# Bias terms of the LSTM and GRU seeded into PSUM by ScalarE over pre-opened banks, with the matching reorder of TensorE work

A Trainium2 kernel in raw Bass, reviewed for correctness before it was run.

## The reference

~~~python
import numpy as np
import jax
import jax.numpy as jnp
def _softmax(x, axis=-1):
    return jax.nn.softmax(x, axis=axis)
def _gelu(x):
    return jax.nn.gelu(x, approximate=True)
def _silu(x):
    return jax.nn.silu(x)
def _sigmoid(x):
    return jax.nn.sigmoid(x)
def _layernorm(x, axis=-1, eps=1e-05):
    m = jnp.mean(x, axis=axis, keepdims=True)
    v = jnp.var(x, axis=axis, keepdims=True)
    return (x - m) / jnp.sqrt(v + eps)
def _scatter_add(tgt, idx, src, axis=0):
    return tgt.at[idx].add(src)
def _segment_sum(src, seg, n):
    return jax.ops.segment_sum(src, seg, n)
kernel_name = 'mk_cond_resid_d2_seqx_r8_6e0e97'
def setup_inputs(seed: int=0):
    np.random.seed(seed)
    _w = jnp.asarray
    def _rec_inputs():
        import jax
        import jax.numpy as jnp
        _rk = jax.random.key(seed)
        x = -0.000125 + 0.9999 * jax.random.normal(jax.random.fold_in(_rk, 1), (32, 32, 128), jnp.float32)
        _lenS = 32 - jax.random.randint(jax.random.fold_in(_rk, 7), (32,), 0, max(1, 32 // 4) + 1, jnp.int32)
        _lenS2 = 32 - jax.random.randint(jax.random.fold_in(_rk, 8), (32,), 0, max(1, 32 // 4) + 1, jnp.int32)
        cond_1024 = -0.00493535 + 1.00056 * jax.random.normal(jax.random.fold_in(_rk, 11), (32, 128), jnp.float32)
        return (x, cond_1024)
    x, cond_1024 = _rec_inputs()
    def _L0_cond_setup():
        import jax, jax.numpy as jnp
        import numpy as np
        import math
        N, T, D, H = (64, 64, 128, 128)
        key = jax.random.key(seed)
        k1, k2, k3, k4 = jax.random.split(key, 4)
        x = jax.random.normal(k1, (N, T, D), dtype=jnp.float32)
        h0 = jax.random.normal(k2, (N, H), dtype=jnp.float32)
        Wx = jax.random.normal(k3, (D, 4 * H), dtype=jnp.float32) / math.sqrt(D)
        Wh = jax.random.normal(k4, (H, 4 * H), dtype=jnp.float32) / math.sqrt(H)
        b = jnp.zeros((4 * H,), dtype=jnp.float32)
        return {'x': x, 'h0': h0, 'Wx': Wx, 'Wh': Wh, 'b': b}
    _L0_cond_all = _L0_cond_setup()
    _L0_cond_in = {k: v for k, v in _L0_cond_all.items() if k in ('Wx', 'Wh', 'b')}
    del _L0_cond_all
    def _L1_cond_setup():
        import jax, jax.numpy as jnp
        import numpy as np
        B, T, D_IN, V_IN, E = (64, 128, 128, 128, 128)
        key = jax.random.key(seed)
        ks = jax.random.split(key, 16)
        s = 0.01
        return {'video': jax.random.normal(ks[0], (B, V_IN), jnp.float32), 'seq': jax.random.normal(ks[1], (B, T, D_IN), jnp.float32), 'W_z': jax.random.normal(ks[2], (D_IN, E), jnp.float32) * s, 'U_z': jax.random.normal(ks[3], (E, E), jnp.float32) * s, 'C_z': jax.random.normal(ks[4], (V_IN, E), jnp.float32) * s, 'b_z': jnp.zeros((E,), jnp.float32), 'W_r': jax.random.normal(ks[5], (D_IN, E), jnp.float32) * s, 'U_r': jax.random.normal(ks[6], (E, E), jnp.float32) * s, 'C_r': jax.random.normal(ks[7], (V_IN, E), jnp.float32) * s, 'b_r': jnp.zeros((E,), jnp.float32), 'W': jax.random.normal(ks[8], (D_IN, E), jnp.float32) * s, 'U': jax.random.normal(ks[9], (E, E), jnp.float32) * s, 'C': jax.random.normal(ks[10], (V_IN, E), jnp.float32) * s, 'b': jnp.zeros((E,), jnp.float32)}
    _L1_cond_all = _L1_cond_setup()
    _L1_cond_in = {k: v for k, v in _L1_cond_all.items() if k in ('W_z', 'U_z', 'C_z', 'b_z', 'W_r', 'U_r', 'C_r', 'b_r', 'W', 'U', 'C', 'b')}
    del _L1_cond_all
    return {'x': x, 'cond_1024': cond_1024, 'L0_cond_Wx': _L0_cond_in['Wx'], 'L0_cond_Wh': _L0_cond_in['Wh'], 'L0_cond_b': _L0_cond_in['b'], 'L1_cond_W_z': _L1_cond_in['W_z'], 'L1_cond_U_z': _L1_cond_in['U_z'], 'L1_cond_C_z': _L1_cond_in['C_z'], 'L1_cond_b_z': _L1_cond_in['b_z'], 'L1_cond_W_r': _L1_cond_in['W_r'], 'L1_cond_U_r': _L1_cond_in['U_r'], 'L1_cond_C_r': _L1_cond_in['C_r'], 'L1_cond_b_r': _L1_cond_in['b_r'], 'L1_cond_W': _L1_cond_in['W'], 'L1_cond_U': _L1_cond_in['U'], 'L1_cond_C': _L1_cond_in['C'], 'L1_cond_b': _L1_cond_in['b']}
def reference(x, cond_1024, L0_cond_Wx, L0_cond_Wh, L0_cond_b, L1_cond_W_z, L1_cond_U_z, L1_cond_C_z, L1_cond_b_z, L1_cond_W_r, L1_cond_U_r, L1_cond_C_r, L1_cond_b_r, L1_cond_W, L1_cond_U, L1_cond_C, L1_cond_b):
    import jax
    import jax.numpy as jnp
    def _L0_cond_ref(x, h0, Wx, Wh, b):
        import jax, jax.numpy as jnp
        import numpy as np
        import math
        N, T, D, H = (64, 64, 128, 128)
        Hdim = h0.shape[1]
        xW = jnp.einsum('ntd,dg->ntg', x, Wx) + b
        def step(carry, xw_t):
            prev_h, prev_c = carry
            a = xw_t + prev_h @ Wh
            i = jax.nn.sigmoid(a[:, :Hdim])
            f = jax.nn.sigmoid(a[:, Hdim:2 * Hdim])
            o = jax.nn.sigmoid(a[:, 2 * Hdim:3 * Hdim])
            g = jnp.tanh(a[:, 3 * Hdim:])
            next_c = f * prev_c + i * g
            next_h = o * jnp.tanh(next_c)
            return ((next_h, next_c), next_h)
        c0 = jnp.zeros_like(h0)
        _, hs = jax.lax.scan(step, (h0, c0), jnp.swapaxes(xW, 0, 1))
        return jnp.swapaxes(hs, 0, 1)
    def _L1_cond_ref(video, seq, W_z, U_z, C_z, b_z, W_r, U_r, C_r, b_r, W, U, C, b):
        import jax, jax.numpy as jnp
        import numpy as np
        B, T, D_IN, V_IN, E = (64, 128, 128, 128, 128)
        vz = video @ C_z + b_z
        vr = video @ C_r + b_r
        vh = video @ C + b
        xz = jnp.einsum('btd,de->bte', seq, W_z)
        xr = jnp.einsum('btd,de->bte', seq, W_r)
        xh = jnp.einsum('btd,de->bte', seq, W)
        def step(h, xs):
            xzt, xrt, xht = xs
            z = jax.nn.sigmoid(xzt + h @ U_z + vz)
            r = jax.nn.sigmoid(xrt + h @ U_r + vr)
            hh = jnp.tanh(xht + r * h @ U + vh)
            h_new = (1.0 - z) * h + z * hh
            return (h_new, h_new)
        h0 = jnp.zeros((seq.shape[0], U.shape[0]), seq.dtype)
        xs = (jnp.swapaxes(xz, 0, 1), jnp.swapaxes(xr, 0, 1), jnp.swapaxes(xh, 0, 1))
        _, out_t = jax.lax.scan(step, h0, xs)
        return jnp.swapaxes(out_t, 0, 1)
    x = x + _L0_cond_ref(x, cond_1024, L0_cond_Wx, L0_cond_Wh, L0_cond_b)
    x = x + _L1_cond_ref(cond_1024, x, L1_cond_W_z, L1_cond_U_z, L1_cond_C_z, L1_cond_b_z, L1_cond_W_r, L1_cond_U_r, L1_cond_C_r, L1_cond_b_r, L1_cond_W, L1_cond_U, L1_cond_C, L1_cond_b)
    return x
_drawn_inputs = setup_inputs
def setup_inputs(seed=0):
    import zlib
    import numpy as np
    out = dict(_drawn_inputs(seed))
    spreads = {'L0_cond_b': (0.0, 0.1),
     'L1_cond_b_z': (0.0, 2.0),
     'L1_cond_b_r': (0.0, 2.0),
     'L1_cond_b': (0.0, 0.1)}
    factors = {'L1_cond_W_z': 8.0,
     'L1_cond_U_z': 64.0,
     'L1_cond_C_z': 8.0,
     'L1_cond_W_r': 31.05,
     'L1_cond_U_r': 200.0,
     'L1_cond_C_r': 21.71,
     'L1_cond_U': 7.479}
    for name, (base, spread) in spreads.items():
        noise = np.random.default_rng([zlib.crc32(name.encode()), seed]).standard_normal(out[name].shape)
        drawn = base * np.exp(spread * noise) if base else spread * noise
        out[name] = jnp.asarray(drawn.astype(out[name].dtype))
    for name, factor in factors.items():
        out[name] = (out[name] * factor).astype(out[name].dtype)
    return out
~~~

## The kernel before

This version passed the check below.

~~~python
import concourse.bass as bass
from concourse import mybir
from contextlib import ExitStack
F32 = mybir.dt.float32
BF16 = mybir.dt.bfloat16
F16 = mybir.dt.float16
ALU = mybir.AluOpType
ACT = mybir.ActivationFunctionType
def lstm_then_gru_residual(nc, x, cond, Wx, Wh, b, W_z, U_z, C_z, b_z, W_r, U_r, C_r, b_r, W, U, C, b_h, out):
    N, T, D = x.shape
    P = 128
    assert D == P and Wx.shape[1] == 4 * P and T % 4 == 0 and 4 * N == P
    NG = 4
    L = NG * N
    TG = P // N
    Q = T // TG
    NP = T // 2
    LAG = 3
    EARLY = (2, 2, 1)
    STEADY = 128
    BUSY = 10
    x_groups = x.rearrange("b (q t) d -> q t b d", t=TG)
    out_groups = out.rearrange("b (q t) d -> q t b d", t=TG)
    ctx = ExitStack()
    with ctx:
        def sb(name, shape, dt=F32):
            return ctx.enter_context(nc.sbuf_tensor(name, shape, dt))
        def bank(name):
            return ctx.enter_context(nc.psum_tensor(name, [P, 512], F32))
        def sem(name):
            return ctx.enter_context(nc.semaphore(name))
        ident = sb("ident", [P, P])
        ident16 = sb("ident16", [P, P], BF16)
        x_rows = sb("x_rows", [P, Q, D])
        cond_rows = sb("cond_rows", [N, D])
        X2 = sb("X2", [P, T * N])
        condT = sb("condT", [P, N])
        Wx_raw = sb("Wx_raw", [P, NG * P])
        Wh_raw = sb("Wh_raw", [P, NG * P])
        Wx_s = sb("Wx_s", [P, NG * P])
        condT_half = sb("condT_half", [P, N])
        Wh_part = sb("Wh_part", [P, 3, NG * P], BF16)
        Wh_left = sb("Wh_left", [P, 1, NG * P])
        gW_raw = sb("gW_raw", [P, 3, P])
        gU_raw = sb("gU_raw", [P, 3, P])
        gC = sb("gC", [P, 3, P])
        gW = sb("gW", [P, 3, P])
        gU = sb("gU", [P, 3, P])
        gb = sb("gb", [P, 3])
        V = sb("V", [P, 3, N])
        V_left = sb("V_left", [P, 3 * N])
        V_part = sb("V_part", [P, 3, 3, N], BF16)
        b_rows = sb("b_rows", [96, P])
        b_left = sb("b_left", [96, P])
        b_part = sb("b_part", [96, 3, P], BF16)
        b_stat = sb("b_stat", [96, P], BF16)
        pick32 = sb("pick32", [96, NG])
        pick = sb("pick", [96, TG, NG, N], BF16)
        gates = sb("gates", [P, 2, 5 * N])
        vu = sb("vu", [P, 2, 2 * N])
        th = sb("th", [P, 2, N])
        H = sb("H", [P, 4 * N])
        H_part = sb("H_part", [P, 2, 2, N], F16)
        X1 = sb("X1", [P, 4 * N])
        G = sb("G", [P, 4 * N])
        tr = sb("tr", [P, 2, N])
        tz = sb("tz", [P, 2, N])
        hh = sb("hh", [P, 2, N])
        RH = sb("RH", [P, 2, N])
        An = sb("An", [P, 2, N])
        Pz = sb("Pz", [P, 2, N])
        Y = sb("Y", [P, 4 * N])
        y_rows = sb("y_rows", [P, D])
        warm = sb("warm", [P, 1])
        busy = sb("busy", [P, P], BF16)
        lstm_ps = [bank("lstm_ps0"), bank("lstm_ps1")]
        rh_ps = [bank("rh_ps0"), bank("rh_ps1")]
        z_ps = [bank("z_ps0"), bank("z_ps1")]
        xT_ps = [rh_ps[0], z_ps[0], z_ps[1]]
        idle_ps = bank("idle_ps")
        XT_GROUPS = [(0, 1), (1, 4), (4, 8)]
        y_ps = bank("y_ps")
        cond_ps = y_ps
        x0_in = sem("x0_in")
        x_in = sem("x_in")
        cond_in = sem("cond_in")
        wx_in = sem("wx_in")
        wh_in = sem("wh_in")
        b_in = sem("b_in")
        gw_in = sem("gw_in")
        gu_in = sem("gu_in")
        gc_in = sem("gc_in")
        gb_in = sem("gb_in")
        ident_zero = sem("ident_zero")
        ident_ready = sem("ident_ready")
        ident16_ready = sem("ident16_ready")
        b_zero = sem("b_zero")
        pick_step = sem("pick_step")
        pick_ready = sem("pick_ready")
        xT_ready = sem("xT_ready")
        condT_ps_ready = sem("condT_ps_ready")
        x2_ready = sem("x2_ready")
        condT_ready = sem("condT_ready")
        wx_ready = sem("wx_ready")
        wh_step = sem("wh_step")
        wh_left_ready = sem("wh_left_ready")
        wh_ready = sem("wh_ready")
        b_step = sem("b_step")
        b_ready = sem("b_ready")
        gw_ready = sem("gw_ready")
        gu_ready = sem("gu_ready")
        v_ps_ready = sem("v_ps_ready")
        v_step = sem("v_step")
        v_ready = sem("v_ready")
        warm_zero = sem("warm_zero")
        busy_zero = sem("busy_zero")
        c_ready = sem("c_ready")
        h_hi_ready = sem("h_hi_ready")
        h_ready = sem("h_ready")
        h_lo_ready = sem("h_lo_ready")
        g_ready = sem("g_ready")
        lstm_pre = sem("lstm_pre")
        gates_ready = sem("gates_ready")
        vu_ready = sem("vu_ready")
        th_ready = sem("th_ready")
        r_pre = sem("r_pre")
        z_pre = sem("z_pre")
        r_ready = sem("r_ready")
        z_ready = sem("z_ready")
        rh_ready = sem("rh_ready")
        hh_pre = sem("hh_pre")
        hh_ready = sem("hh_ready")
        pz_ready = sem("pz_ready")
        x1_ready = sem("x1_ready")
        x1_used = sem("x1_used")
        y_ready = sem("y_ready")
        yT_ready = sem("yT_ready")
        y_rows_ready = sem("y_rows_ready")
        out_done = sem("out_done")
        block = ctx.enter_context(nc.Block())
        def r_cols(g):
            return rh_ps[g // 2 % 2][:, g % 2 * 2 * N:g % 2 * 2 * N + N]
        def hh_cols(g):
            return rh_ps[g // 2 % 2][:, g % 2 * 2 * N + N:g % 2 * 2 * N + 2 * N]
        def z_cols(g):
            return z_ps[g // 2 % 2][:, g % 2 * N:g % 2 * N + N]
        def split(engine, on, whole, left, part, step, base):
            on.tensor_copy(part(0), whole).then_inc(step, 1)
            engine.wait_ge(step, base + 1)
            on.tensor_tensor(left, whole, part(0), ALU.subtract).then_inc(step, 1)
            engine.wait_ge(step, base + 2)
            on.tensor_copy(part(1), left).then_inc(step, 1)
            engine.wait_ge(step, base + 3)
            on.tensor_tensor(part(2), left, part(1), ALU.subtract).then_inc(step, 1)
            engine.wait_ge(step, base + 4)
        def run_slots(slot):
            for t in range(T + LAG):
                slot(t)
        @block.sync
        def _(sp):
            sp.dma_start(x_rows[:, 0, :], x_groups[0]).then_inc(x0_in, 16)
            sp.wait_ge(b_zero, 1)
            for k in range(3):
                sp.dma_start(b_rows[32 * k:32 * k + NG, :], b.rearrange("(g d) -> g d", g=NG)).then_inc(b_in, 16)
            sp.dma_start(Wh_raw[:, :], Wh).then_inc(wh_in, 16)
            for j in range(TG):
                sp.dma_start(x_rows[j * N:(j + 1) * N, 1:Q, :],
                             x.rearrange("b (q t) d -> t b q d", t=TG)[j, :, 1:Q, :]).then_inc(x_in, 16)
            for j, w in enumerate((C_r, C_z, C)):
                sp.dma_start(gC[:, j, :], w).then_inc(gc_in, 16)
            for j, w in enumerate((b_r, b_z, b_h)):
                sp.dma_start(gb[:, j:j + 1], w.rearrange("(d a) -> d a", a=1)).then_inc(gb_in, 16)
            for j, w in enumerate((W_r, W_z, W)):
                sp.dma_start(gW_raw[:, j, :], w).then_inc(gw_in, 16)
            for j, w in enumerate((U_r, U_z, U)):
                sp.dma_start(gU_raw[:, j, :], w).then_inc(gu_in, 16)
            with sp.Fori(0, Q) as q:
                sp.wait_ge(y_rows_ready, q + 1)
                sp.dma_start(out_groups[bass.ds(q, 1)], y_rows[:, :]).then_inc(out_done, 16)
            sp.wait_ge(out_done, 16 * Q)
        @block.gpsimd
        def _(pool):
            nc.gpsimd.memset(ident[:, :], 0.0).then_inc(ident_zero, 1)
            pool.wait_ge(ident_zero, 1)
            nc.gpsimd.affine_select(out=ident[:, :], in_=ident[:, :], compare_op=ALU.not_equal, fill=1.0,
                                    base=0, pattern=[[-1, P]], channel_multiplier=1).then_inc(ident_ready, 1)
            nc.gpsimd.memset(pick32[:, :], 0.0).then_inc(pick_step, 1)
            for k in range(3):
                pool.wait_ge(pick_step, k + 1)
                nc.gpsimd.affine_select(out=pick32[:, :], in_=pick32[:, :], compare_op=ALU.not_equal,
                                        fill=1.0, base=-32 * k, pattern=[[-1, NG]],
                                        channel_multiplier=1).then_inc(pick_step, 1)
            pool.wait_ge(pick_step, 4)
            for g in range(NG):
                nc.gpsimd.tensor_scalar(pick[:, :, g, :], pick32[:, g:g + 1].rearrange("p (a b) -> p a b", a=1)
                                        .to_broadcast([96, TG, N]), 0.5 if g < 3 else 1.0, None,
                                        ALU.mult).then_inc(pick_ready, 1)
            pool.wait_ge(v_ready, 3)
            split(pool, nc.gpsimd, V[:, :, :].rearrange("p g n -> p (g n)"), V_left[:, :],
                  lambda k: V_part[:, k, :, :].rearrange("p g n -> p (g n)"), v_step, 0)
            def slot(t):
                if t % 2 == 0 and 2 <= t <= T:
                    p = t // 2 - 1
                    pool.wait_ge(h_ready, 2 * p + 2)
                    if p == 0:
                        pool.wait_ge(x2_ready, 3)
                    if p >= 2:
                        pool.wait_ge(x1_used, p - 1)
                        pool.wait_ge(y_ready, p - 1)
                    c = 2 * p % 4 * N
                    nc.gpsimd.tensor_tensor(X1[:, c:c + 2 * N], X2[:, p * 2 * N:(p + 1) * 2 * N],
                                            H[:, c:c + 2 * N], ALU.add).then_inc(x1_ready, 1)
                if t % 2 == 0 and t >= 4:
                    p = t // 2 - 2
                    pool.wait_ge(g_ready, 2 * p + 3)
                    if p % 2 == 0 and p >= 2:
                        pool.wait_ge(yT_ready, p // 2)
                    c = 2 * p % 4 * N
                    nc.gpsimd.tensor_tensor(Y[:, c:c + 2 * N], X1[:, c:c + 2 * N], G[:, c:c + 2 * N],
                                            ALU.add).then_inc(y_ready, 1)
            run_slots(slot)
        @block.scalar
        def _(act):
            act.dma_start(Wx_raw[:, :], Wx).then_inc(wx_in, 16)
            act.dma_start(cond_rows[:, :], cond).then_inc(cond_in, 16)
            act.wait_ge(warm_zero, 1)
            nc.scalar.activation(warm[:, :], warm[:, :], ACT.Tanh)
            act.wait_ge(condT_ps_ready, 1)
            nc.scalar.mul(condT_half[:, :], cond_ps[:, 0:N], 0.5).then_inc(condT_ready, 1)
            nc.scalar.copy(condT[:, :], cond_ps[:, 0:N]).then_inc(condT_ready, 1)
            def x2_copy(i):
                a, e = XT_GROUPS[i]
                act.wait_ge(xT_ready, i + 1)
                nc.scalar.mul(X2[:, a * P:e * P], xT_ps[i][:, 0:(e - a) * P], 2.0).then_inc(x2_ready, 1)
            x2_copy(0)
            def wh_part(k, src, scale_ifo, scale_g):
                nc.scalar.mul(Wh_part[:, k, 0:3 * P], src[:, 0:3 * P], scale_ifo).then_inc(wh_step, 1)
                nc.scalar.mul(Wh_part[:, k, 3 * P:], src[:, 3 * P:], scale_g).then_inc(wh_step, 1)
            act.wait_ge(wh_in, 16)
            wh_part(0, Wh_raw, 0.25, 0.5)
            act.wait_ge(wh_left_ready, 2)
            wh_part(1, Wh_left[:, 0, :], 1.0, 1.0)
            def slot(t):
                g = t - LAG
                if t < T:
                    act.wait_ge(lstm_pre, t + 1)
                    nc.scalar.activation(gates[:, t % 2, 0:L], lstm_ps[t // TG % 2][:, t % TG * L:(t % TG + 1) * L],
                                         ACT.Tanh).then_inc(gates_ready, 1)
                if g >= 0:
                    act.wait_ge(r_pre, g + 1)
                    nc.scalar.activation(tr[:, g % 2, :], r_cols(g), ACT.Tanh).then_inc(r_ready, 1)
                    act.wait_ge(z_pre, g + 1)
                    nc.scalar.activation(tz[:, g % 2, :], z_cols(g), ACT.Tanh).then_inc(z_ready, 1)
                if t < T:
                    act.wait_ge(c_ready, t + 2)
                    nc.scalar.activation(th[:, t % 2, :], gates[:, (t + 1) % 2, L:L + N], ACT.Tanh,
                                         scale=0.5).then_inc(th_ready, 1)
                if g >= 0:
                    act.wait_ge(hh_pre, g + 1)
                    nc.scalar.activation(hh[:, g % 2, :], hh_cols(g), ACT.Tanh).then_inc(hh_ready, 1)
                if t < 2:
                    x2_copy(t + 1)
                if t == 1:
                    act.wait_ge(gw_in, 48)
                    nc.scalar.mul(gW[:, 0:2, :], gW_raw[:, 0:2, :], 0.25).then_inc(gw_ready, 1)
                    nc.scalar.mul(gW[:, 2, :], gW_raw[:, 2, :], 0.5).then_inc(gw_ready, 1)
            run_slots(slot)
        @block.vector
        def _(dve):
            nc.vector.memset(busy[:, :], 0.0).then_inc(busy_zero, 1)
            nc.vector.memset(b_rows[:, :], 0.0).then_inc(b_zero, 1)
            nc.vector.memset(warm[:, :], 0.0).then_inc(warm_zero, 1)
            nc.vector.memset(gates[:, 0, L:L + N], 0.0).then_inc(c_ready, 1)
            nc.vector.memset(G[:, 3 * N:4 * N], 0.0).then_inc(g_ready, 1)
            dve.wait_ge(ident_ready, 1)
            nc.vector.tensor_copy(ident16[:, :], ident[:, :]).then_inc(ident16_ready, 1)
            def lstm_weights(dst, raw, arrived, ready):
                dve.wait_ge(arrived, 16)
                nc.vector.tensor_scalar(dst[:, 0:3 * P], raw[:, 0:3 * P], 0.25, None, ALU.mult).then_inc(ready, 1)
                nc.vector.tensor_scalar(dst[:, 3 * P:], raw[:, 3 * P:], 0.5, None, ALU.mult).then_inc(ready, 1)
            lstm_weights(Wx_s, Wx_raw, wx_in, wx_ready)
            dve.wait_ge(b_in, 48)
            split(dve, nc.vector, b_rows[:, :], b_left[:, :], lambda k: b_part[:, k, :], b_step, 0)
            for k in range(3):
                nc.vector.tensor_copy(b_stat[32 * k:32 * k + 32, :],
                                      b_part[32 * k:32 * k + 32, k, :]).then_inc(b_ready, 1)
            def wh_split():
                dve.wait_ge(wh_step, 2)
                for c, e, f in ((0, 3 * P, 0.25), (3 * P, 4 * P, 0.5)):
                    nc.vector.scalar_tensor_tensor(out=Wh_left[:, 0, c:e], in0=Wh_raw[:, c:e], scalar=f,
                                                   in1=Wh_part[:, 0, c:e], op0=ALU.mult,
                                                   op1=ALU.subtract).then_inc(wh_left_ready, 1)
                dve.wait_ge(wh_step, 4)
                nc.vector.tensor_tensor(Wh_part[:, 2, :], Wh_left[:, 0, :], Wh_part[:, 1, :],
                                        ALU.subtract).then_inc(wh_ready, 1)
            wh_split()
            def v_setup():
                dve.wait_ge(gb_in, 48)
                dve.wait_ge(v_ps_ready, 1)
                for g in range(3):
                    nc.vector.tensor_scalar(V[:, g, :], cond_ps[:, 128 + g * N:128 + (g + 1) * N],
                                            gb[:, g:g + 1], 0.5 if g < 2 else 1.0,
                                            ALU.add, ALU.mult).then_inc(v_ready, 1)
            def stt(out_, in0, scalar, in1, op0, op1):
                return nc.vector.scalar_tensor_tensor(out=out_, in0=in0, scalar=scalar, in1=in1, op0=op0, op1=op1)
            def slot(t):
                g = t - LAG
                b_, gb_ = t % 2, g % 2
                hc, gc, gp = t % 4 * N, g % 4 * N, (g - 1) % 4 * N
                if t < T:
                    if t == 0:
                        dve.wait_ge(c_ready, 1)
                    dve.wait_ge(gates_ready, t + 1)
                    stt(vu[:, b_, :], gates[:, b_, 0:2 * N], 1.0, gates[:, b_, 3 * N:5 * N],
                        ALU.add, ALU.mult).then_inc(vu_ready, 1)
                if g >= 0:
                    dve.wait_ge(r_ready, g + 1)
                    stt(RH[:, gb_, :], tr[:, gb_, :], 1.0, G[:, gp:gp + N], ALU.add, ALU.mult).then_inc(rh_ready, 1)
                if t < T:
                    dve.wait_ge(vu_ready, t + 1)
                    stt(gates[:, 1 - b_, L:L + N], vu[:, b_, N:2 * N], 0.5, vu[:, b_, 0:N],
                        ALU.mult, ALU.add).then_inc(c_ready, 1)
                if g >= 0:
                    dve.wait_ge(z_ready, g + 1)
                    stt(An[:, gb_, :], tz[:, gb_, :], -1.0, G[:, gp:gp + N], ALU.add, ALU.mult)
                if t < T:
                    dve.wait_ge(th_ready, t + 1)
                    stt(H_part[:, b_, 0, :], gates[:, b_, 2 * N:3 * N], 1.0, th[:, b_, :],
                        ALU.add, ALU.mult).then_inc(h_hi_ready, 1)
                    stt(H[:, hc:hc + N], gates[:, b_, 2 * N:3 * N], 1.0, th[:, b_, :],
                        ALU.add, ALU.mult).then_inc(h_ready, 1)
                if g >= 0:
                    dve.wait_ge(hh_ready, g + 1)
                    stt(Pz[:, gb_, :], tz[:, gb_, :], 1.0, hh[:, gb_, :], ALU.add, ALU.mult).then_inc(pz_ready, 1)
                if t < T - 1:
                    dve.wait_ge(h_ready, t + 1)
                    nc.vector.tensor_tensor(H_part[:, b_, 1, :], H[:, hc:hc + N], H_part[:, b_, 0, :],
                                            ALU.subtract).then_inc(h_lo_ready, 1)
                if g >= 0:
                    dve.wait_ge(pz_ready, g + 1)
                    stt(G[:, gc:gc + N], An[:, gb_, :], -0.5, Pz[:, gb_, :], ALU.mult, ALU.add).then_inc(g_ready, 1)
                if t == 0:
                    v_setup()
                if t == 1:
                    dve.wait_ge(gu_in, 48)
                    nc.vector.tensor_scalar(gU[:, :, :], gU_raw[:, :, :], 0.25, None, ALU.mult).then_inc(gu_ready, 1)
                if t % TG == 3 and t >= 7:
                    y_out(t // TG - 1)
            def y_out(q):
                dve.wait_ge(yT_ready, q + 1)
                if q >= 1:
                    dve.wait_ge(out_done, 16 * q)
                nc.vector.tensor_scalar(y_rows[:, :], y_ps[:, 0:P], 0.5, None, ALU.mult).then_inc(y_rows_ready, 1)
            run_slots(slot)
            y_out(Q - 1)
        @block.tensor
        def _(pe):
            def mm(out_, lhsT, rhs, start=False):
                return nc.tensor.matmul(out_, lhsT, rhs, start=start, stop=False, skip_group_check=True)
            def x_transpose(i):
                a, e = XT_GROUPS[i]
                pe.wait_ge(x0_in if i == 0 else x_in, 16 if i == 0 else 16 * TG)
                for q in range(a, e):
                    last = nc.tensor.transpose(xT_ps[i][:, (q - a) * P:(q - a + 1) * P], x_rows[:, q, :], ident[:, :])
                last.then_inc(xT_ready, 1)
            def lstm_bias(k):
                mm(lstm_ps[k % 2][:, :], b_stat[:, :], pick[:, :, :, :].rearrange("p t g n -> p (t g n)"),
                   start=(k > 0))
            def gate_cols(k, g):
                return lstm_ps[k % 2][:, :].rearrange("p (t w) -> p t w", t=TG)[:, :, g * N:(g + 1) * N]
            def lstm_x(k, g, start=False):
                mm(gate_cols(k, g), Wx_s[:, g * P:(g + 1) * P], X2[:, k * P:(k + 1) * P], start)
            def gru_const(p):
                for k in range(3):
                    mm(z_ps[p % 2][:, 0:2 * N], ident16[:, :], V_part[:, k, 1:2, :].to_broadcast([P, 2, N]),
                       start=(k == 0))
                for k in range(3):
                    for j in range(2):
                        mm(rh_ps[p % 2][:, j * 2 * N:(j + 1) * 2 * N], ident16[:, :],
                           V_part[:, k, 0:3:2, :], start=(k == 0 and j == 0))
            def gru_x(p, j):
                a = 2 * p % 4 * N
                if j == 1:
                    dst = z_ps[p % 2][:, 0:2 * N]
                else:
                    dst = rh_ps[p % 2][:, 0:4 * N].rearrange("p (t w) -> p t w", t=2)[:, :, j // 2 * N:(j // 2 + 1) * N]
                return mm(dst, gW[:, j, :], X1[:, a:a + 2 * N])
            def keep_busy(n, cols=512):
                for _ in range(n):
                    nc.tensor.matmul(idle_ps[:, 0:cols], busy[:, :], busy[:, 0:1].to_broadcast([P, cols]),
                                     start=True, stop=True, skip_group_check=True)
            pe.wait_ge(busy_zero, 1)
            keep_busy(BUSY)
            pe.wait_ge(ident_ready, 1)
            pe.wait_ge(cond_in, 16)
            nc.tensor.transpose(cond_ps[:, 0:N], cond_rows[:, :], ident[0:N, 0:N]).then_inc(condT_ps_ready, 1)
            x_transpose(0)
            keep_busy(2)
            pe.wait_ge(wx_ready, 2)
            pe.wait_ge(x2_ready, 1)
            for g in range(NG):
                lstm_x(0, g, start=(g == 0))
            pe.wait_ge(b_ready, 3)
            pe.wait_ge(pick_ready, NG)
            pe.wait_ge(condT_ready, 2)
            pe.wait_ge(wh_in, 16)
            def recurrent(t, g, part, hpart):
                return mm(gate_cols(t // TG, g)[:, t % TG, :], Wh_part[:, part, g * P:(g + 1) * P],
                          H_part[:, (t - 1) % 2, hpart, :])
            def slot(t):
                k, s_ = t // TG, t % TG
                g = t - LAG
                if t == 0:
                    lstm_bias(0)
                    for gate in range(NG):
                        last = mm(gate_cols(0, gate)[:, 0, :], Wh_raw[:, gate * P:(gate + 1) * P],
                                  condT[:, :] if gate == 3 else condT_half[:, :])
                    last.then_inc(lstm_pre, 1)
                elif t < T:
                    if t == 1:
                        pe.wait_ge(wh_step, 4)
                        pe.wait_ge(wh_ready, 1)
                    pe.wait_ge(h_hi_ready, t)
                    for gate in range(NG):
                        for part in range(3):
                            recurrent(t, gate, part, 0)
                    pe.wait_ge(h_lo_ready, t)
                    for gate in range(NG):
                        for part in range(2):
                            last = recurrent(t, gate, part, 1)
                    last.then_inc(lstm_pre, 1)
                if t == 0:
                    x_transpose(1)
                    pe.wait_ge(gc_in, 48)
                    for j in range(3):
                        last = nc.tensor.matmul(cond_ps[:, 128 + j * N:128 + (j + 1) * N], gC[:, j, :], condT[:, :],
                                                start=(j == 0), stop=True, skip_group_check=True)
                    last.then_inc(v_ps_ready, 1)
                if t == 1:
                    x_transpose(2)
                if t < LAG:
                    keep_busy(EARLY[t])
                if g >= 0:
                    gp = (g - 1) % 4 * N
                    if g == 0:
                        pe.wait_ge(gu_ready, 1)
                    pe.wait_ge(g_ready, g + 1)
                    mm(r_cols(g), gU[:, 0, :], G[:, gp:gp + N]).then_inc(r_pre, 1)
                    mm(z_cols(g), gU[:, 1, :], G[:, gp:gp + N]).then_inc(z_pre, 1)
                even = t % 2 == 0 and 2 <= t <= T
                if even:
                    p = t // 2 - 1
                    if p == 0:
                        pe.wait_ge(ident16_ready, 1)
                        pe.wait_ge(v_step, 4)
                        pe.wait_ge(x2_ready, 3)
                        gru_const(0)
                        pe.wait_ge(gw_ready, 2)
                    pe.wait_ge(x1_ready, p + 1)
                    gru_x(p, 0)
                if t % 2 == 1 and 3 <= t < T:
                    p = t // 2
                    if p >= 2:
                        pe.wait_ge(hh_ready, 2 * p - 2)
                        pe.wait_ge(z_ready, 2 * p - 2)
                    gru_const(p)
                if g >= 0:
                    pe.wait_ge(rh_ready, g + 1)
                    mm(hh_cols(g), gU[:, 2, :], RH[:, g % 2, :]).then_inc(hh_pre, 1)
                    keep_busy(1, STEADY)
                if even:
                    gru_x(p, 1)
                    gru_x(p, 2).then_inc(x1_used, 1)
                if k + 1 < Q:
                    if s_ == 0:
                        if k >= 1:
                            pe.wait_ge(gates_ready, TG * k)
                        lstm_bias(k + 1)
                    if t == 1:
                        pe.wait_ge(x2_ready, 2)
                    if s_ % 2 == 1:
                        lstm_x(k + 1, s_ - 1)
                        lstm_x(k + 1, s_)
                if s_ == 3 and t >= 7:
                    y_transpose(k - 1)
            def y_transpose(q):
                pe.wait_ge(y_ready, 2 * q + 2)
                if q >= 1:
                    pe.wait_ge(y_rows_ready, q)
                nc.tensor.transpose(y_ps[:, 0:P], Y[:, :], ident[:, :]).then_inc(yT_ready, 1)
            run_slots(slot)
            y_transpose(Q - 1)
_INS = ['x', 'cond_1024', 'L0_cond_Wx', 'L0_cond_Wh', 'L0_cond_b',
        'L1_cond_W_z', 'L1_cond_U_z', 'L1_cond_C_z', 'L1_cond_b_z',
        'L1_cond_W_r', 'L1_cond_U_r', 'L1_cond_C_r', 'L1_cond_b_r',
        'L1_cond_W', 'L1_cond_U', 'L1_cond_C', 'L1_cond_b']
def kernel(**inputs):
    import numpy as _np
    import concourse.bacc as _bacc
    from concourse import mybir as _mybir
    from concourse.bass_utils import run_bass_kernel_spmd as _run
    nc = _bacc.Bacc("TRN2", target_bir_lowering=False, num_devices=1)
    arrays, args = {}, []
    for name in _INS:
        a = _np.ascontiguousarray(inputs[name])
        arrays[f"in_{name}_dram"] = a
        args.append(nc.dram_tensor(f"in_{name}_dram", a.shape, _mybir.dt.from_np(a.dtype), kind="ExternalInput").ap())
    args.append(nc.dram_tensor("out_0_dram", inputs["x"].shape, _mybir.dt.float32, kind="ExternalOutput").ap())
    lstm_then_gru_residual(nc, *args)
    r = _run(nc, [arrays], core_ids=[0])
    return r.results[0]["out_0_dram"]
~~~

## The change

The change removes the bias matmuls and the three-way bf16 splits that fed them. Each accumulation bank is opened once by a zero matmul with `start=True`, which sets its written-bits. ScalarE then copies the fp32 bias (`b_wide`, `V_rh`, `V_z`) into the bank before each group, and every real matmul accumulates onto it with `start=False`. This takes work off TensorE and GpSimd, moves the input projections ahead of the candidate matmul, and retunes the filler matmuls.

~~~diff
--- before.py
+++ after.py
@@ -15,11 +15,11 @@
     TG = P // N
     Q = T // TG
     NP = T // 2
     LAG = 3
-    EARLY = (2, 2, 1)
-    STEADY = 128
-    BUSY = 10
+    TAIL = 512
+    FILL = 128
+    BUSY = 8
     x_groups = x.rearrange("b (q t) d -> q t b d", t=TG)
     out_groups = out.rearrange("b (q t) d -> q t b d", t=TG)
     ctx = ExitStack()
     with ctx:
@@ -29,9 +29,8 @@
             return ctx.enter_context(nc.psum_tensor(name, [P, 512], F32))
         def sem(name):
             return ctx.enter_context(nc.semaphore(name))
         ident = sb("ident", [P, P])
-        ident16 = sb("ident16", [P, P], BF16)
         x_rows = sb("x_rows", [P, Q, D])
         cond_rows = sb("cond_rows", [N, D])
         X2 = sb("X2", [P, T * N])
         condT = sb("condT", [P, N])
@@ -46,17 +45,12 @@
         gC = sb("gC", [P, 3, P])
         gW = sb("gW", [P, 3, P])
         gU = sb("gU", [P, 3, P])
         gb = sb("gb", [P, 3])
-        V = sb("V", [P, 3, N])
-        V_left = sb("V_left", [P, 3 * N])
-        V_part = sb("V_part", [P, 3, 3, N], BF16)
-        b_rows = sb("b_rows", [96, P])
-        b_left = sb("b_left", [96, P])
-        b_part = sb("b_part", [96, 3, P], BF16)
-        b_stat = sb("b_stat", [96, P], BF16)
-        pick32 = sb("pick32", [96, NG])
-        pick = sb("pick", [96, TG, NG, N], BF16)
+        V_rh = sb("V_rh", [P, 2, 2, N])
+        V_z = sb("V_z", [P, 2, N])
+        b_cols = sb("b_cols", [P, NG])
+        b_wide = sb("b_wide", [P, TG, NG, N])
         gates = sb("gates", [P, 2, 5 * N])
         vu = sb("vu", [P, 2, 2 * N])
         th = sb("th", [P, 2, N])
         H = sb("H", [P, 4 * N])
@@ -92,27 +86,24 @@
         gc_in = sem("gc_in")
         gb_in = sem("gb_in")
         ident_zero = sem("ident_zero")
         ident_ready = sem("ident_ready")
-        ident16_ready = sem("ident16_ready")
-        b_zero = sem("b_zero")
-        pick_step = sem("pick_step")
-        pick_ready = sem("pick_ready")
+        opened = sem("opened")
         xT_ready = sem("xT_ready")
         condT_ps_ready = sem("condT_ps_ready")
         x2_ready = sem("x2_ready")
         condT_ready = sem("condT_ready")
         wx_ready = sem("wx_ready")
         wh_step = sem("wh_step")
         wh_left_ready = sem("wh_left_ready")
         wh_ready = sem("wh_ready")
-        b_step = sem("b_step")
         b_ready = sem("b_ready")
         gw_ready = sem("gw_ready")
         gu_ready = sem("gu_ready")
         v_ps_ready = sem("v_ps_ready")
-        v_step = sem("v_step")
         v_ready = sem("v_ready")
+        lstm_seeded = sem("lstm_seeded")
+        gru_seeded = sem("gru_seeded")
         warm_zero = sem("warm_zero")
         busy_zero = sem("busy_zero")
         c_ready = sem("c_ready")
         h_hi_ready = sem("h_hi_ready")
@@ -143,26 +134,15 @@
         def hh_cols(g):
             return rh_ps[g // 2 % 2][:, g % 2 * 2 * N + N:g % 2 * 2 * N + 2 * N]
         def z_cols(g):
             return z_ps[g // 2 % 2][:, g % 2 * N:g % 2 * N + N]
-        def split(engine, on, whole, left, part, step, base):
-            on.tensor_copy(part(0), whole).then_inc(step, 1)
-            engine.wait_ge(step, base + 1)
-            on.tensor_tensor(left, whole, part(0), ALU.subtract).then_inc(step, 1)
-            engine.wait_ge(step, base + 2)
-            on.tensor_copy(part(1), left).then_inc(step, 1)
-            engine.wait_ge(step, base + 3)
-            on.tensor_tensor(part(2), left, part(1), ALU.subtract).then_inc(step, 1)
-            engine.wait_ge(step, base + 4)
         def run_slots(slot):
             for t in range(T + LAG):
                 slot(t)
         @block.sync
         def _(sp):
             sp.dma_start(x_rows[:, 0, :], x_groups[0]).then_inc(x0_in, 16)
-            sp.wait_ge(b_zero, 1)
-            for k in range(3):
-                sp.dma_start(b_rows[32 * k:32 * k + NG, :], b.rearrange("(g d) -> g d", g=NG)).then_inc(b_in, 16)
+            sp.dma_start(b_cols[:, :], b.rearrange("(g d) -> d g", g=NG), allow_slow_non_contiguous=True).then_inc(b_in, 16)
             sp.dma_start(Wh_raw[:, :], Wh).then_inc(wh_in, 16)
             for j in range(TG):
                 sp.dma_start(x_rows[j * N:(j + 1) * N, 1:Q, :],
                              x.rearrange("b (q t) d -> t b q d", t=TG)[j, :, 1:Q, :]).then_inc(x_in, 16)
@@ -183,28 +163,14 @@
             nc.gpsimd.memset(ident[:, :], 0.0).then_inc(ident_zero, 1)
             pool.wait_ge(ident_zero, 1)
             nc.gpsimd.affine_select(out=ident[:, :], in_=ident[:, :], compare_op=ALU.not_equal, fill=1.0,
                                     base=0, pattern=[[-1, P]], channel_multiplier=1).then_inc(ident_ready, 1)
-            nc.gpsimd.memset(pick32[:, :], 0.0).then_inc(pick_step, 1)
-            for k in range(3):
-                pool.wait_ge(pick_step, k + 1)
-                nc.gpsimd.affine_select(out=pick32[:, :], in_=pick32[:, :], compare_op=ALU.not_equal,
-                                        fill=1.0, base=-32 * k, pattern=[[-1, NG]],
-                                        channel_multiplier=1).then_inc(pick_step, 1)
-            pool.wait_ge(pick_step, 4)
-            for g in range(NG):
-                nc.gpsimd.tensor_scalar(pick[:, :, g, :], pick32[:, g:g + 1].rearrange("p (a b) -> p a b", a=1)
-                                        .to_broadcast([96, TG, N]), 0.5 if g < 3 else 1.0, None,
-                                        ALU.mult).then_inc(pick_ready, 1)
-            pool.wait_ge(v_ready, 3)
-            split(pool, nc.gpsimd, V[:, :, :].rearrange("p g n -> p (g n)"), V_left[:, :],
-                  lambda k: V_part[:, k, :, :].rearrange("p g n -> p (g n)"), v_step, 0)
             def slot(t):
                 if t % 2 == 0 and 2 <= t <= T:
                     p = t // 2 - 1
                     pool.wait_ge(h_ready, 2 * p + 2)
-                    if p == 0:
-                        pool.wait_ge(x2_ready, 3)
+                    if p in (0, 2, 8):
+                        pool.wait_ge(x2_ready, 1 + (p > 0) + (p > 2))
                     if p >= 2:
                         pool.wait_ge(x1_used, p - 1)
                         pool.wait_ge(y_ready, p - 1)
                     c = 2 * p % 4 * N
@@ -224,8 +190,19 @@
             act.dma_start(Wx_raw[:, :], Wx).then_inc(wx_in, 16)
             act.dma_start(cond_rows[:, :], cond).then_inc(cond_in, 16)
             act.wait_ge(warm_zero, 1)
             nc.scalar.activation(warm[:, :], warm[:, :], ACT.Tanh)
+            def seed_lstm(k):
+                nc.scalar.copy(lstm_ps[k % 2][:, :], b_wide[:, :, :, :].rearrange("p t g n -> p (t g n)")
+                               ).then_inc(lstm_seeded, 1)
+            def seed_gru(p):
+                nc.scalar.copy(rh_ps[p % 2][:, 0:4 * N], V_rh[:, :, :, :].rearrange("p t g n -> p (t g n)")
+                               ).then_inc(gru_seeded, 1)
+                nc.scalar.copy(z_ps[p % 2][:, 0:2 * N], V_z[:, :, :].rearrange("p t n -> p (t n)")
+                               ).then_inc(gru_seeded, 1)
+            act.wait_ge(b_ready, NG)
+            act.wait_ge(opened, 2)
+            seed_lstm(0)
             act.wait_ge(condT_ps_ready, 1)
             nc.scalar.mul(condT_half[:, :], cond_ps[:, 0:N], 0.5).then_inc(condT_ready, 1)
             nc.scalar.copy(condT[:, :], cond_ps[:, 0:N]).then_inc(condT_ready, 1)
             def x2_copy(i):
@@ -259,32 +236,43 @@
                     act.wait_ge(hh_pre, g + 1)
                     nc.scalar.activation(hh[:, g % 2, :], hh_cols(g), ACT.Tanh).then_inc(hh_ready, 1)
                 if t < 2:
                     x2_copy(t + 1)
+                if t == 0:
+                    seed_lstm(1)
                 if t == 1:
                     act.wait_ge(gw_in, 48)
                     nc.scalar.mul(gW[:, 0:2, :], gW_raw[:, 0:2, :], 0.25).then_inc(gw_ready, 1)
                     nc.scalar.mul(gW[:, 2, :], gW_raw[:, 2, :], 0.5).then_inc(gw_ready, 1)
+                    act.wait_ge(v_ready, 3)
+                    act.wait_ge(opened, 5)
+                    seed_gru(0)
+                if t == 2:
+                    act.wait_ge(opened, 6)
+                if t % 2 == 0 and 2 <= t < T:
+                    if t >= 4:
+                        act.wait_ge(hh_ready, t - 2)
+                    seed_gru(t // 2)
+                if t % TG == TG - 1 and t // TG + 2 < Q:
+                    act.wait_ge(gates_ready, t + 1)
+                    seed_lstm(t // TG + 2)
             run_slots(slot)
         @block.vector
         def _(dve):
             nc.vector.memset(busy[:, :], 0.0).then_inc(busy_zero, 1)
-            nc.vector.memset(b_rows[:, :], 0.0).then_inc(b_zero, 1)
             nc.vector.memset(warm[:, :], 0.0).then_inc(warm_zero, 1)
             nc.vector.memset(gates[:, 0, L:L + N], 0.0).then_inc(c_ready, 1)
             nc.vector.memset(G[:, 3 * N:4 * N], 0.0).then_inc(g_ready, 1)
-            dve.wait_ge(ident_ready, 1)
-            nc.vector.tensor_copy(ident16[:, :], ident[:, :]).then_inc(ident16_ready, 1)
             def lstm_weights(dst, raw, arrived, ready):
                 dve.wait_ge(arrived, 16)
                 nc.vector.tensor_scalar(dst[:, 0:3 * P], raw[:, 0:3 * P], 0.25, None, ALU.mult).then_inc(ready, 1)
                 nc.vector.tensor_scalar(dst[:, 3 * P:], raw[:, 3 * P:], 0.5, None, ALU.mult).then_inc(ready, 1)
+            dve.wait_ge(b_in, 16)
+            for g in range(NG):
+                nc.vector.tensor_scalar(b_wide[:, :, g, :], b_cols[:, g:g + 1].rearrange("p (a b) -> p a b", a=1)
+                                        .to_broadcast([P, TG, N]), 0.5 if g < 3 else 1.0, None,
+                                        ALU.mult).then_inc(b_ready, 1)
             lstm_weights(Wx_s, Wx_raw, wx_in, wx_ready)
-            dve.wait_ge(b_in, 48)
-            split(dve, nc.vector, b_rows[:, :], b_left[:, :], lambda k: b_part[:, k, :], b_step, 0)
-            for k in range(3):
-                nc.vector.tensor_copy(b_stat[32 * k:32 * k + 32, :],
-                                      b_part[32 * k:32 * k + 32, k, :]).then_inc(b_ready, 1)
             def wh_split():
                 dve.wait_ge(wh_step, 2)
                 for c, e, f in ((0, 3 * P, 0.25), (3 * P, 4 * P, 0.5)):
                     nc.vector.scalar_tensor_tensor(out=Wh_left[:, 0, c:e], in0=Wh_raw[:, c:e], scalar=f,
@@ -296,10 +284,11 @@
             wh_split()
             def v_setup():
                 dve.wait_ge(gb_in, 48)
                 dve.wait_ge(v_ps_ready, 1)
-                for g in range(3):
-                    nc.vector.tensor_scalar(V[:, g, :], cond_ps[:, 128 + g * N:128 + (g + 1) * N],
+                for g, dst in enumerate((V_rh[:, :, 0, :], V_z[:, :, :], V_rh[:, :, 1, :])):
+                    nc.vector.tensor_scalar(dst, cond_ps[:, 128 + g * N:128 + (g + 1) * N]
+                                            .rearrange("p (a n) -> p a n", a=1).to_broadcast([P, 2, N]),
                                             gb[:, g:g + 1], 0.5 if g < 2 else 1.0,
                                             ALU.add, ALU.mult).then_inc(v_ready, 1)
             def stt(out_, in0, scalar, in1, op0, op1):
                 return nc.vector.scalar_tensor_tensor(out=out_, in0=in0, scalar=scalar, in1=in1, op0=op0, op1=op1)
@@ -354,55 +343,49 @@
             run_slots(slot)
             y_out(Q - 1)
         @block.tensor
         def _(pe):
-            def mm(out_, lhsT, rhs, start=False):
-                return nc.tensor.matmul(out_, lhsT, rhs, start=start, stop=False, skip_group_check=True)
+            def mm(out_, lhsT, rhs):
+                return nc.tensor.matmul(out_, lhsT, rhs, start=False, stop=False, skip_group_check=True)
             def x_transpose(i):
                 a, e = XT_GROUPS[i]
                 pe.wait_ge(x0_in if i == 0 else x_in, 16 if i == 0 else 16 * TG)
                 for q in range(a, e):
                     last = nc.tensor.transpose(xT_ps[i][:, (q - a) * P:(q - a + 1) * P], x_rows[:, q, :], ident[:, :])
                 last.then_inc(xT_ready, 1)
-            def lstm_bias(k):
-                mm(lstm_ps[k % 2][:, :], b_stat[:, :], pick[:, :, :, :].rearrange("p t g n -> p (t g n)"),
-                   start=(k > 0))
             def gate_cols(k, g):
                 return lstm_ps[k % 2][:, :].rearrange("p (t w) -> p t w", t=TG)[:, :, g * N:(g + 1) * N]
-            def lstm_x(k, g, start=False):
-                mm(gate_cols(k, g), Wx_s[:, g * P:(g + 1) * P], X2[:, k * P:(k + 1) * P], start)
-            def gru_const(p):
-                for k in range(3):
-                    mm(z_ps[p % 2][:, 0:2 * N], ident16[:, :], V_part[:, k, 1:2, :].to_broadcast([P, 2, N]),
-                       start=(k == 0))
-                for k in range(3):
-                    for j in range(2):
-                        mm(rh_ps[p % 2][:, j * 2 * N:(j + 1) * 2 * N], ident16[:, :],
-                           V_part[:, k, 0:3:2, :], start=(k == 0 and j == 0))
+            def lstm_x(k, g):
+                mm(gate_cols(k, g), Wx_s[:, g * P:(g + 1) * P], X2[:, k * P:(k + 1) * P])
             def gru_x(p, j):
                 a = 2 * p % 4 * N
                 if j == 1:
                     dst = z_ps[p % 2][:, 0:2 * N]
                 else:
                     dst = rh_ps[p % 2][:, 0:4 * N].rearrange("p (t w) -> p t w", t=2)[:, :, j // 2 * N:(j // 2 + 1) * N]
                 return mm(dst, gW[:, j, :], X1[:, a:a + 2 * N])
+            def zeros(bank_, cols=512):
+                return nc.tensor.matmul(bank_[:, 0:cols], busy[:, :], busy[:, 0:1].to_broadcast([P, cols]),
+                                        start=True, stop=True, skip_group_check=True)
             def keep_busy(n, cols=512):
                 for _ in range(n):
-                    nc.tensor.matmul(idle_ps[:, 0:cols], busy[:, :], busy[:, 0:1].to_broadcast([P, cols]),
-                                     start=True, stop=True, skip_group_check=True)
+                    zeros(idle_ps, cols)
+            def open_bank(bank_):
+                zeros(bank_).then_inc(opened, 1)
             pe.wait_ge(busy_zero, 1)
+            open_bank(lstm_ps[0])
+            open_bank(lstm_ps[1])
             keep_busy(BUSY)
             pe.wait_ge(ident_ready, 1)
             pe.wait_ge(cond_in, 16)
             nc.tensor.transpose(cond_ps[:, 0:N], cond_rows[:, :], ident[0:N, 0:N]).then_inc(condT_ps_ready, 1)
             x_transpose(0)
             keep_busy(2)
             pe.wait_ge(wx_ready, 2)
             pe.wait_ge(x2_ready, 1)
+            pe.wait_ge(lstm_seeded, 1)
             for g in range(NG):
-                lstm_x(0, g, start=(g == 0))
-            pe.wait_ge(b_ready, 3)
-            pe.wait_ge(pick_ready, NG)
+                lstm_x(0, g)
             pe.wait_ge(condT_ready, 2)
             pe.wait_ge(wh_in, 16)
             def recurrent(t, g, part, hpart):
                 return mm(gate_cols(t // TG, g)[:, t % TG, :], Wh_part[:, part, g * P:(g + 1) * P],
@@ -410,9 +393,8 @@
             def slot(t):
                 k, s_ = t // TG, t % TG
                 g = t - LAG
                 if t == 0:
-                    lstm_bias(0)
                     for gate in range(NG):
                         last = mm(gate_cols(0, gate)[:, 0, :], Wh_raw[:, gate * P:(gate + 1) * P],
                                   condT[:, :] if gate == 3 else condT_half[:, :])
                     last.then_inc(lstm_pre, 1)
@@ -437,53 +419,49 @@
                                                 start=(j == 0), stop=True, skip_group_check=True)
                     last.then_inc(v_ps_ready, 1)
                 if t == 1:
                     x_transpose(2)
-                if t < LAG:
-                    keep_busy(EARLY[t])
+                if t == 0:
+                    keep_busy(2)
+                if t == 1:
+                    pe.wait_ge(x2_ready, 2)
+                    open_bank(rh_ps[0])
+                    open_bank(rh_ps[1])
+                    open_bank(z_ps[0])
+                if t == 2:
+                    pe.wait_ge(x2_ready, 3)
+                    open_bank(z_ps[1])
                 if g >= 0:
                     gp = (g - 1) % 4 * N
                     if g == 0:
                         pe.wait_ge(gu_ready, 1)
                     pe.wait_ge(g_ready, g + 1)
                     mm(r_cols(g), gU[:, 0, :], G[:, gp:gp + N]).then_inc(r_pre, 1)
                     mm(z_cols(g), gU[:, 1, :], G[:, gp:gp + N]).then_inc(z_pre, 1)
-                even = t % 2 == 0 and 2 <= t <= T
-                if even:
+                if t % 2 == 0 and 2 <= t <= T:
                     p = t // 2 - 1
                     if p == 0:
-                        pe.wait_ge(ident16_ready, 1)
-                        pe.wait_ge(v_step, 4)
-                        pe.wait_ge(x2_ready, 3)
-                        gru_const(0)
                         pe.wait_ge(gw_ready, 2)
+                    pe.wait_ge(gru_seeded, 2 * p + 2)
                     pe.wait_ge(x1_ready, p + 1)
                     gru_x(p, 0)
-                if t % 2 == 1 and 3 <= t < T:
-                    p = t // 2
-                    if p >= 2:
-                        pe.wait_ge(hh_ready, 2 * p - 2)
-                        pe.wait_ge(z_ready, 2 * p - 2)
-                    gru_const(p)
+                    gru_x(p, 1)
+                if s_ % 2 == 1 and k + 1 < Q:
+                    if s_ == 1:
+                        pe.wait_ge(lstm_seeded, k + 2)
+                    lstm_x(k + 1, s_ - 1)
+                    lstm_x(k + 1, s_)
                 if g >= 0:
                     pe.wait_ge(rh_ready, g + 1)
                     mm(hh_cols(g), gU[:, 2, :], RH[:, g % 2, :]).then_inc(hh_pre, 1)
-                    keep_busy(1, STEADY)
-                if even:
-                    gru_x(p, 1)
-                    gru_x(p, 2).then_inc(x1_used, 1)
-                if k + 1 < Q:
-                    if s_ == 0:
-                        if k >= 1:
-                            pe.wait_ge(gates_ready, TG * k)
-                        lstm_bias(k + 1)
-                    if t == 1:
-                        pe.wait_ge(x2_ready, 2)
-                    if s_ % 2 == 1:
-                        lstm_x(k + 1, s_ - 1)
-                        lstm_x(k + 1, s_)
+                if t % 2 == 0 and 2 <= t <= T:
+                    gru_x(t // 2 - 1, 2).then_inc(x1_used, 1)
                 if s_ == 3 and t >= 7:
                     y_transpose(k - 1)
+                if t < T:
+                    keep_busy(1, FILL)
+                else:
+                    keep_busy(1, TAIL)
             def y_transpose(q):
                 pe.wait_ge(y_ready, 2 * q + 2)
                 if q >= 1:
                     pe.wait_ge(y_rows_ready, q)
~~~

## The check

The check is the build for the chip, then a run in the instruction-level simulator with its race detector on. The run must end, and the outputs must be finite and agree with the reference within bounds. The ways it can end:

A. it passes
B. a data race: two accesses to the same memory (SBUF, PSUM or DRAM) that nothing orders, a PSUM bank conflict among them
C. a semaphore race: a wait that different increments can meet, or an increment or clear that is not ordered with a wait and can change what the wait sees
D. deadlock or hang: instructions wait on each other for ever, whether the build finds the cycle, the simulator stops, or the run times out
E. NaN or inf turns up in an output or on the way
F. wrong values: finite, but they differ from the reference by more than the check allows
G. a read of memory that was never written or still holds another tile's data, or an access out of bounds
H. the build refuses the kernel: no space, an operand or instruction that the hardware rules do not allow, or a check of the builder such as low-precision accumulation
I. the chip stops the program with an error

## The review, before the run

**Written-bits.** This is the riskiest idea in the change. The Trainium skill's PSUM page says ScalarE writes neither set nor clear the bits, and that a matmul without the first flag adds where the bit is set. `open_bank` writes all 512 columns and 128 partitions with `start=True`, so every bit in the bank is set.
- After opening, no `start=True` reaches `lstm_ps`, `rh_ps` or `z_ps`. `keep_busy` uses `idle_ps`; the condition and y work uses `y_ps`.
- The x transposes into `rh_ps[0]`, `z_ps[0]` and `z_ps[1]` come before their openings. `x2_ready` 2 guards the first two and `x2_ready` 3 guards `z_ps[1]`.

**LSTM banks.**
- `seed_lstm(0)` waits `opened` 2, and PE waits `lstm_seeded` 1 before `lstm_x(0, g)`.
- `seed_lstm(j)` makes the count j+1. PE waits `lstm_seeded, k + 2` before writing group k+1, which matches.
- `seed_lstm(k+2)` at t=4k+3 waits `gates_ready, t + 1`, the last read of that bank. The `lstm_pre` wait already covers PE's last write.
- Seeds 2 to 7 fall at t=3 to 23, so none is missing.

**GRU banks.**
- `opened` reaches 5 after `rh_ps[0]`, `rh_ps[1]` and `z_ps[0]`, and 6 after `z_ps[1]`. ACT waits 5 before `seed_gru(0)` and 6 before `seed_gru(1)`.
- Each `seed_gru` adds two. PE waits `2 * p + 2`; p=15 needs 32, and 16 seeds give 32.
- Reuse: at slot t=2p, ACT waits `hh_ready, t - 2`, which is step 2p-3, the last step of pair p-2. The earlier z read is on the same engine. The r, z and hh matmuls of that step had signalled their `_pre` semaphores.
- PE writes at that time go to the other bank: `gru_x(p-1, 2)`, then the r and z matmuls of pair p-1.
- Within a bank, the next `mm(r_cols(g))` waits `g_ready, g + 1`. That follows DVE's use of the previous `hh`, so ACT's reads are finished.

**`y_ps`.** PE no longer waits `v_step`, but `v_setup` is still ordered before `y_transpose(0)` through `v_ready`, `gru_seeded` and later `g_ready`.

**Deadlock.**
- PE slot 1 needs `x2_ready` 2 and `lstm_seeded` 2, both from ACT slot 0.
- ACT slot 1 needs `xT_ready` 3, `opened` 5 (PE slot 1) and `v_ready` 3 (DVE slot 0).
- PE slot 2 needs `x2_ready` 3 and `gru_seeded` 2 from ACT slot 1. ACT slot 2 needs `opened` 6, which PE issues before its GRU waits. There is no cycle.
- ACT's waits on its own `hh_ready` and `gates_ready` are for increments it has already issued.

**GpSimd.** X1 now waits `x2_ready` 1, 2 and 3 at p=0, 2 and 8. Pair p reads columns 64p to 64p+64, and the copies end at 128, 512 and 1024, so the thresholds fit. `x1_used` still follows all three reads of X1.

**Reordering.** `gru_x(p, 0)` and `gru_x(p, 1)` now precede the hh matmul but touch pair p, while step g belongs to pair p-1. `gru_x(p, 2)` in slot 2p+2 precedes the first hh matmul of that pair in slot 2p+3.

**Layouts and scales.**
- `b_wide` is (t g n), matching `gate_cols`, with 0.5 for i, f, o and 1.0 for g, as `pick` had.
- `V_rh` is (t, r/h, n), matching `r_cols` and `hh_cols`. `V_z` matches `z_cols`.
- The order `C_r, C_z, C` maps correctly to the three destinations.

**Numerics and uninitialised reads.** The bias is now plain fp32 and no worse than three bf16 parts. Banks, `b_cols`, `V_rh` and `V_z` are filled and waited for before use.

**Least trust.** The `b_cols` load reads `b` with stride 128 in its last dimension, 512 four-byte runs, and relies on `allow_slow_non_contiguous=True` being accepted by the builder. The descriptor count is far below the 65,535-per-engine limit. Next comes the reliance on the simulator leaving the written-bits alone under a ScalarE write.

A 0.87, B 0.03, C 0.01, D 0.02, E 0.005, F 0.025, G 0.005, H 0.03, I 0.005
Forecast: A.

## The result

The version passed the check.

## An earlier try

An earlier version of this change failed with a data race:

~~~text
PsumBankConflict: PSUM bank conflict (core 0): Activation READ(rh_ps0) and the earlier PE WRITE(rh_ps0) both use PSUM bank 2, partitions 0-31, and nothing orders them: the earlier instruction is PE instruction #109 and engine Activation is only synchronized with PE instructions through #107. Two engines may not access one 2048-byte PSUM bank within the same 32-partition quadrant at the same time, reads included and whether or not their bytes overlap (here partitions 0-127 on PE and 0-127 on Activation): the bank is one single-ported RAM per partition and the hardware does not arbitrate. On trn2 the NEFF runs to completion and NRT reports TRAINIUM_NC_ERROR_TYPE_PSUM_COLLISION (NRT_EXEC_COMPLETED_WITH_ERR, code 1004), a colliding read can return corrupted data and a colliding Activation or DVE write is mostly dropped; measured for every pairing of a PE write, an Activation read or write and a DVE read or write in one block, clean across quadrants and across banks. Order the two with a semaphore wait, or put them on different banks. (neuron-cc's scheduler fences such pairs, in a pass concourse does not run; Tile serializes the accesses to each PSUM bank.)
[cut]
~~~

From that version to this one:

~~~diff
--- before.py
+++ after.py
@@ -249,8 +249,11 @@
                 if t == 2:
                     act.wait_ge(opened, 6)
                 if t % 2 == 0 and 2 <= t < T:
+                    if t >= 4:
+                        act.wait_ge(hh_ready, t - 2)
                     seed_gru(t // 2)
                 if t % TG == TG - 1 and t // TG + 2 < Q:
+                    act.wait_ge(gates_ready, t + 1)
                     seed_lstm(t // TG + 2)
             run_slots(slot)
         @block.vector
@@ -442,21 +445,16 @@
                     pe.wait_ge(x1_ready, p + 1)
                     gru_x(p, 0)
                     gru_x(p, 1)
-                if t % 2 == 1 and 3 <= t:
-                    gru_x((t - 3) // 2, 2).then_inc(x1_used, 1)
-                if t == 1:
-                    pe.wait_ge(x2_ready, 2)
-                    pe.wait_ge(lstm_seeded, 2)
-                    lstm_x(1, 0)
                 if s_ % 2 == 1 and k + 1 < Q:
+                    if s_ == 1:
+                        pe.wait_ge(lstm_seeded, k + 2)
+                    lstm_x(k + 1, s_ - 1)
                     lstm_x(k + 1, s_)
                 if g >= 0:
                     pe.wait_ge(rh_ready, g + 1)
                     mm(hh_cols(g), gU[:, 2, :], RH[:, g % 2, :]).then_inc(hh_pre, 1)
-                if s_ % 2 == 0 and 1 <= t and k + 1 < Q:
-                    if s_ == 0:
-                        pe.wait_ge(lstm_seeded, k + 2)
-                    lstm_x(k + 1, s_)
+                if t % 2 == 0 and 2 <= t <= T:
+                    gru_x(t // 2 - 1, 2).then_inc(x1_used, 1)
                 if s_ == 3 and t >= 7:
                     y_transpose(k - 1)
                 if t < T:
~~~

## Why

**The rh bank, where the earlier try failed.** Its report says ACT's read of `rh_ps0` was synchronized with PE only through #107, while PE #109 wrote the same bank. Counting matmuls and transposes from 1 places these in slot t=3 of the earlier version:
- Before the slots: 2 openings, 8 fillers, 1 cond transpose, 1 x transpose, 2 fillers and 4 `lstm_x`, 18 in all.
- Slots 0, 1 and 2: 13, 30 and 25, which gives 86.
- Slot 3: 20 recurrent matmuls, which gives 106.
- #107 is then `mm(r_cols(g), gU[:, 0, :], G[:, gp:gp + N]).then_inc(r_pre, 1)`, #108 the z matmul, and #109 `gru_x((t - 3) // 2, 2)`, which is `gru_x(0, 2)` into `rh_ps[0]`.

ACT reads `r_cols(0)` as soon as `r_pre` reaches 1. Nothing held #109 back until that read ended. The bytes differ, but the bank is the same.

**What holds now.** `gru_x(t // 2 - 1, 2).then_inc(x1_used, 1)` stands in even slots. For pair p it runs in slot 2p+2, where ACT's r, z and hh reads belong to step 2p-1, in the other bank. The first r matmul of pair p comes one slot later, in PE order, so its `r_pre` covers `gru_x(p, 2)`. The hh matmul also writes the bank ACT reads for r, but it waits `rh_ready, g + 1`, which DVE gives only after `r_ready`. The next r matmul waits `g_ready, g + 1`, which follows the previous hh read.

**Seeding again.** `seed_gru(t // 2)` overwrites the bank of the pair two back. ACT has by then waited on that pair's last `hh_pre`, and `act.wait_ge(hh_ready, t - 2)` also waits for ACT's own read to finish. PE enters the bank again only after `pe.wait_ge(gru_seeded, 2 * p + 2)`. For LSTM, `act.wait_ge(gates_ready, t + 1)` and `pe.wait_ge(lstm_seeded, k + 2)` do the same work. With 16 GRU seeds of two increments the last wait, 32, is met; eight LSTM seeds meet the last wait of 8.

**Accumulating onto a ScalarE seed.** `open_bank` sets the bits over a whole bank, and `mm` now always has `start=False`. By the Trainium skill's PSUM page, engine writes leave those bits alone, so matmuls add onto the seed. One `start=True` left in `lstm_x` would clear the bits over the bank, and later matmuls there would overwrite the seed in columns not yet written again: wrong values (not run).

**Opening over the x transposes.** `pe.wait_ge(x2_ready, 2)` and `pe.wait_ge(x2_ready, 3)` keep the zero matmuls behind ACT's copies out of those banks. Without the second, the opening of `z_ps[1]` could collide with the third copy (not run).

**Not settled.** The step between the tries also added the two ACT self-waits and regrouped `lstm_x`. The report shown stops at one conflict and is cut, so no run shows whether the self-waits or the regrouping were needed. The tie of #109 to its line rests on the count above; it fits the reported bank and the sync point.

## On a chip

No chip run is shown. The property on which the seeding rests, that a ScalarE copy neither sets nor clears the written-bits and that later matmuls add where they are set, is stated as measured on trn2 in the Trainium skill's PSUM page. The same page calls 0 the only seed value that is safe whatever the bits hold, so the nonzero seeds here depend on `open_bank` and on no later first-flag write to those banks. Whether the shorter PE stream keeps the array warm, and what the strided `b_cols` load costs, is left open by the simulator pass.

## The review in hindsight

The forecast was right, and its step "Written-bits", on what it called the riskiest idea, holds: it followed the bits from `open_bank` through every later matmul and found no `start=True` that reaches a seeded bank. The counts (`k + 2`, `2 * p + 2`, 32 from 16 seeds) and the bank parity at each seeding closed most of the rest.

There is a gap. Under "Reordering" the review says `gru_x(p, 2)` "precedes the first hh matmul of that pair". Taken without the slot numbers beside it, that shows only that the sum is complete before it is read. The tighter bound is the r matmul of the pair: anything PE writes to the bank after `r_pre` fires, without waiting for ACT's read of `r_cols` to end, can collide with that read. The earlier try met the bound in the quoted words, though not the slot 2p+2, because its `gru_x` in slot 3 also came before the hh matmul, and it still failed. The passing order satisfies the tighter bound, since slot 2p+2 comes before slot 2p+3, so the conclusion stands. "Least trust" went to the `b_cols` load and the written-bits, not to this placement.

## What to carry to other kernels

When a matmul is moved to fill a wait, list every semaphore that already lets another engine read the same PSUM bank. A write issued after that increment, with no wait for the read to end, can collide even when its columns are different, so check by bank and quadrant and not by bytes. When seeds in PSUM replace bias matmuls, check at least these things for each bank: that a first matmul set all its bits, that no later first-flag matmul or transpose touches it, that each new seed waits for the last read and the last matmul write, and that the first matmul onto a seed waits for that seed.
